# A change to a kernel

A Trainium2 kernel in raw Bass. Each change is traced through the code before it is run; then its result is given, and at the end why.

## The inputs

From the reference program:

~~~python
kernel_name = 'mk_perceiver_d1_seqx_r2_20d557'
~~~

The reference program's inputs, by name, type and shape:

~~~text
x: float32 [128, 32, 512]
ctx_1024: float32 [128, 257, 512]
mask_BxSxS2_ik0: int32 [128, 32, 257]
L0_xattn_Wq: float32 [512, 512]
L0_xattn_bq: float32 [512]
L0_xattn_Wk: float32 [512, 512]
L0_xattn_bk: float32 [512]
L0_xattn_Wv: float32 [512, 512]
L0_xattn_bv: float32 [512]
L0_xattn_Wo: float32 [512, 512]
L0_xattn_bo: float32 [512]
L0_attn_Wqkv: float32 [1536, 512]
L0_attn_Wout: float32 [512, 512]
L0_ffn_W: float32 [8, 512, 512]
L0_ffn_b: float32 [8, 512]
L0_ffn_logits: float32 [8]
L0_ffn_u: float32 [8]
~~~

## The kernel

This version passes the check below. Parts that the changes do not touch are left out, as marked.

~~~python
import math
from contextlib import ExitStack
import concourse.bass as bass
from concourse import mybir
F32 = mybir.dt.float32
F32R = mybir.dt.float32r
I32 = mybir.dt.int32
U32 = mybir.dt.uint32
ALU = mybir.AluOpType
ACT = mybir.ActivationFunctionType
AX = mybir.AxisListType
P = 128
B, S, D, H = 128, 32, 512, 16
DK = D // H
KEYS = 257
NK = KEYS - 1
C = D // P
HG = P // DK
TOK = B * S
SUP = 512
NSUP = TOK // SUP
TILES = SUP // P
# ... lines 23 to 25 left out
SCALE = float(DK) ** -0.5
# ... lines 27 to 29 left out
def wait(eng, sem, value):
    if not (isinstance(value, int) and value <= 0):
        eng.wait_ge(sem, value)
def product3(eng, out, w_hi, w_lo, m_hi, m_lo):
    last = None
    for c in range(C):
        for k, (w, m) in enumerate(((w_hi, m_hi), (w_hi, m_lo), (w_lo, m_hi))):
            last = eng.matmul(out, w(c), m(c), start=(c == 0 and k == 0), stop=(c == C - 1 and k == 2))
    return last
def inverse_deviation(dve, x, w, step_sem, base, tiles=range(TILES)):
    stats, mv, small = w["stats"], w["mv"], w["small"]
    span = slice(tiles[0], tiles[-1] + 1)
# ... lines 42 to 53 left out
    dve.tensor_scalar(y.bitcast(I32), v.bitcast(I32), -0.5, MAGIC, ALU.mult, ALU.add).then_inc(step_sem, 1)
    for k in range(NEWTON):
        dve.wait_ge(step_sem, base + (4 + 3 * k))
        dve.scalar_tensor_tensor(t2, v, -0.5, y, ALU.mult, ALU.mult).then_inc(step_sem, 1)
        dve.wait_ge(step_sem, base + (5 + 3 * k))
        dve.tensor_tensor(t2, t2, y, ALU.mult).then_inc(step_sem, 1)
        dve.wait_ge(step_sem, base + (6 + 3 * k))
        dve.scalar_tensor_tensor(y, t2, 1.5, y, ALU.add, ALU.mult).then_inc(step_sem, 1)
def normalise(dve, x, xn, w, done, step_sem, base, tiles=range(TILES)):
    dve.wait_ge(step_sem, base + LN_STEPS)
    for t in tiles:
        i = dve.tensor_scalar(xn[:, t, :], x[:, t, :], w["mv"][:, t, 0:1], w["small"][:, 1, t:t + 1],
                              ALU.subtract, ALU.mult)
    i.then_inc(done, 1)
def layer_norm(dve, x, xn, w, done, step_sem, base, tiles=range(TILES)):
# ... lines 69 to 73 left out
def split_context(dve, w, p, par, h):
    raw = w["ctx"][:, par, h]
    keys = slice(h * NK, (h + 1) * NK)
# ... lines 77 to 88 left out
def self_weight_high(act, w, n):
    act.wait_ge(w["w_in"][n], 16)
    act.copy(w["c_hi"][n].rearrange("p c n -> p (c n)"),
             w["staging"][n].rearrange("p c n -> p (c n)")).then_inc(w["w_hi_done"], 1)
def self_weight_low(dve, w, n):
    dve.wait_ge(w["w_hi_done"], n + 1)
    dve.tensor_tensor(w["c_lo"][n].rearrange("p c n -> p (c n)"), w["staging"][n].rearrange("p c n -> p (c n)"),
                      w["c_hi"][n].bitcast(F32).rearrange("p c n -> p (c n)"),
                      ALU.subtract).then_inc(w["w_lo_done"], 1)
def phase_a(nc, io, w, scr):
    with ExitStack() as ctx:
        def sb(name, shape, dt=F32):
            return ctx.enter_context(nc.sbuf_tensor("a_" + name, shape, dt))
        def sem(name):
            return ctx.enter_context(nc.semaphore("a_" + name))
        raw = sb("raw", [P, 4, C, D])
        wq_hi = sb("wq_hi", [P, C, D], F32R)
        wq_lo = sb("wq_lo", [P, C, D], F32R)
# ... lines 107 to 110 left out
        x = sb("x", [P, 2, TILES, D])
# ... lines 112 to 115 left out
        ps = ctx.enter_context(nc.psum_tensor("a_ps", [P, 8, 512], F32))
        PROJ, TRN, VL = (0, 1), (2, 3, 4, 5), 6
# ... lines 118 to 133 left out
        def _(sp):
            def load(s, par):
                wait(sp, transposed, 4 * (s - 1))
# ... lines 137 to 184 left out
        def _(act):
            def high(s, par, c):
                act.wait_ge(transposed, s * 4 + (c + 1))
                if c == 0:
                    wait(act, q_mm, (s - 1) * 4)
                act.copy(xt_hi[:, par, c, :], ps[:, TRN[c], :]).then_inc(xt_hi_done, 1)
            def weight(k):
                act.wait_ge(weights_in[k], 16)
                act.copy(hi[k][:], raw[:, k]).then_inc(hi_done, 1)
            def step(s, par, norm=True, turn=True):
                if isinstance(s, int) and s < 2:
                    weight((2, 1)[s])
                for g in range(C):
                    act.wait_ge(q_mm, s * 4 + (g + 1))
                    if g == 0:
                        wait(act, q_stored[par], stored_before(s))
                    act.activation(q[:, par, :, g, :], ps[:, PROJ[g % 2], :].rearrange("p (a t) -> p a t", t=64),
                                   ACT.Identity, bias=bqs[:, g:g + 1], scale=SCALE).then_inc(q_evac, 1)
# ... lines 203 to 205 left out
            def select():
# ... lines 207 to 209 left out
                act.activation(pick[:, 1, :], pick[:, 6, :], ACT.Ln, scale=-1.0).then_inc(pick_act, 1)
                act.wait_ge(pick_dve, 2)
                act.activation(pick[:, 4, :], pick[:, 0, :], ACT.Exp, bias=pick[:, 3, 0:1],
# ... lines 213 to 225 left out
        def _(dve):
# ... lines 227 to 231 left out
            def lows(s, par, chunks=range(C)):
                for c in chunks:
                    dve.wait_ge(xt_hi_done, s * 4 + (c + 1))
                    dve.tensor_tensor(xt_lo[:, par, c, :], ps[:, TRN[c], :], xt_hi[:, par, c, :].bitcast(F32),
# ... lines 236 to 243 left out
            def last_values():
                dve.wait_ge(vl_mm, 1)
                for g in range(C):
                    i = dve.tensor_scalar(w["v_last"][:, :, g], ps[:, VL, g * B:(g + 1) * B], bv[:, g:g + 1],
                                          None, ALU.add)
                i.then_inc(vl_done, 1)
            def largest_logit():
# ... lines 251 to 253 left out
                dve.tensor_scalar(pick[:, 3, 0:1], pick[:, 2, 0:1], -1.0, None, ALU.mult).then_inc(pick_dve, 1)
            def select():
# ... lines 256 to 263 left out
                dve.max_index(w["choice"][:], best[:], pick[:, 4, :]).then_inc(pick_dve, 1)
# ... lines 265 to 270 left out
            dve.tensor_scalar(bqs[:], bq[:], SCALE, None, ALU.mult).then_inc(bqs_done, 1)
# ... lines 272 to 287 left out
        def _(pe):
            def turn_chunk(s, par, c):
                if c == 0:
                    pe.wait_ge(xn_done, s + 1)
                wait(pe, xt_lo_done, s * 4 + (c - 3))
                for t in range(TILES):
                    i = pe.transpose(ps[:, TRN[c], t * P:(t + 1) * P], x[:, par, t, c * P:(c + 1) * P],
                                     w["ident"][:])
                i.then_inc(transposed, 1)
            def step(s, par, norm=True, turn=True):
                pe.wait_ge(xt_lo_done, s * 4 + 4)
                for g in range(C):
                    wait(pe, q_evac, s * 4 + (g - 1))
                    product3(pe, ps[:, PROJ[g % 2], :],
# ... lines 302 to 306 left out
            def last_values():
                pe.wait_ge(weights_in[2], 16)
                pe.wait_ge(last_in, 16)
                for g in range(C):
                    for c in range(C):
                        i = pe.matmul(ps[:, VL, g * B:(g + 1) * B], raw[:, 2, c, g * P:(g + 1) * P],
# ... lines 313 to 328 left out
def phase_b(nc, io, w, scr):
    with ExitStack() as ctx:
        def sb(name, shape, dt=F32):
            return ctx.enter_context(nc.sbuf_tensor("b_" + name, shape, dt))
        def sem(name):
            return ctx.enter_context(nc.semaphore("b_" + name))
# ... lines 335 to 339 left out
        mask = sb("mask", [P, 2, 2, KEYS])
# ... lines 341 to 344 left out
        pr = sb("pr", [P, 2, C, KEYS])
# ... lines 346 to 348 left out
        pt = sb("pt", [P, 2, 2, D])
# ... lines 350 to 352 left out
        x = sb("x", [P, D])
        x2 = w["row"]
        bo = sb("bo", [P, D])
        gate = sb("gates", [1, 2 * C])
        one = sb("one", [P, 1])
        ps = ctx.enter_context(nc.psum_tensor("b_ps", [P, 8, 512], F32))
        PROJ, SC, PT, OUT = (0, 1), (2, 3, 4), (5, 6), 7
# ... lines 360 to 367 left out
        sc_mm, masked, exp_done = sem("sc_mm"), sem("masked"), sem("exp_done")
        inv_done, norm_done = sem("inv_done"), sem("norm_done")
        pt_mm, pt_evac = sem("pt_mm"), sem("pt_evac")
        pv_mm, o_done = sem("pv_mm"), sem("o_done")
# ... lines 372 to 375 left out
        def bank(g, h, par):
            return SC[(h * C + g + (2 if par else 0)) % 3]
        FIRST, LAST = 1, PAIRS // 2 - 1
        @block.sync
        def _(sp):
            def load_ctx(p, par):
                wait(sp, cx_done, (p - 1) * 2)
                load_context(sp, io, w, p, par)
            def load_small(p, par):
                wait(sp, mask_ready, p)
                for j in range(HG):
                    sp.dma_start(mask_raw[j * S:(j + 1) * S], io["mask"][p]).then_inc(mask_in, 16)
                wait(sp, qb_ready, (p - 1) * 8)
                sp.dma_start(qt[:, par], scr["q_pairs"][p]).then_inc(q_in[par], 16)
            def residual_in(k):
                wait(sp, x2_done, k)
# ... lines 392 to 415 left out
            sp.wait_ge(x2_stored, 16 * TILES)
# ... lines 417 to 420 left out
            sp.dma_start(w["staging"][0], io["wqkv"][0]).then_inc(w["w_in"][0], 16)
            sp.wait_ge(pv_mm, (PAIRS - 1) * 2)
            sp.dma_start(w["staging"][1], io["wqkv"][1]).then_inc(w["w_in"][1], 16)
            result_out(QUADS - 1)
        @block.gpsimd
        def _(pool):
            def expand(p, par, h, nth):
                if h == 0:
                    pool.wait_ge(q_in[par], nth * 16)
                wait(pool, sc_mm, (p * 2 + (h - 1)) * 4)
                for j in range(HG):
                    r = slice(j * DK, (j + 1) * DK)
                    pool.tensor_tensor(qb_hi[r, h, :, r], qt[r, par, :, h * S:(h + 1) * S],
                                       one[r].unsqueeze(1).to_broadcast([DK, C, S]), ALU.mult).then_inc(qb_hi_done, 1)
                for j in range(HG):
                    r = slice(j * DK, (j + 1) * DK)
                    pool.wait_ge(qb_hi_done, (p * 2 + h) * 4 + (j + 1))
                    pool.tensor_tensor(qb_lo[r, h, :, r], qt[r, par, :, h * S:(h + 1) * S],
# ... lines 439 to 455 left out
        def _(act):
            def step(p, par, attend=True, project=True, ahead=True):
                def evac(n):
# ... lines 459 to 461 left out
                    if n < 4:
                        if n == 0:
                            wait(act, sc_mm, (p - 1) * 8)
                        act.activation(kt_hi[:, par, n, :, 0:NK], ps[:, PROJ[n % 2], :].rearrange(
                            "p (h k) -> p h k", h=2), ACT.Identity, bias=w["bk"][:, n:n + 1]).then_inc(k_hi_done, 1)
                    else:
                        if n == 4:
                            wait(act, pv_mm, (p - 1) * 2)
                            if isinstance(p, int) and p == 1:
                                act.wait_ge(w["q_stored"][1], 16 * (NSUP // 2))
                        act.copy(v[:, par, n - 4, :], ps[:, PROJ[n % 2], :]).then_inc(v_done, 1)
                def exps(h, groups):
                    if not attend:
                        return
                    b = (p - 1) * 2 + h
                    if groups[0] == 0:
                        wait(act, pt_mm, (b - 1) * 2)
                    for g in groups:
                        act.wait_ge(masked, b * 4 + (g + 1))
                        act.activation(pr[:, h, g, :], sm[:, h, g, :], ACT.Exp, bias=low[:, h, g:g + 1],
                                       scale=-1.0, accum_out=rsum[:, h, g:g + 1]).then_inc(exp_done, 1)
                def pt_out(h):
# ... lines 484 to 486 left out
                    for kc in range(2):
                        act.wait_ge(pt_mm, b * 2 + (kc + 1))
                        if kc == 0:
                            wait(act, pv_mm, b - 1)
                        act.copy(pt[:, h, kc, :], ps[:, PT[kc], :]).then_inc(pt_evac, 1)
                for n in range(4):
                    evac(n)
                    exps(*SCORES_AFTER[n])
# ... lines 495 to 513 left out
        def _(dve):
            def split(p, par, h):
                if h == 0:
                    wait(dve, proj_mm, (p - 1) * 8)
# ... lines 518 to 522 left out
            def step(p, par, attend=True, project=True, ahead=True):
                def mask_rows(h, groups):
# ... lines 525 to 527 left out
                    if groups[0] == 0:
                        if h == 0:
                            dve.wait_ge(mask_ready, p)
                        wait(dve, exp_done, (b - 1) * 4)
                    for g in groups:
                        dve.wait_ge(sc_mm, b * 4 + (g + 1))
                        dve.memset(gate[:, h * C + g:h * C + g + 1], 0.0)
                        dve.tensor_tensor_reduce(sm[:, h, g, :], ps[:, bank(g, h, par), 0:KEYS],
                                                 mask[:, 1 - par, h, :], -1.0, FAR, ALU.add, ALU.min,
                                                 low[:, h, g:g + 1]).then_inc(masked, 1)
                def k_low(n):
# ... lines 539 to 541 left out
                    dve.scalar_tensor_tensor(kt_lo[:, par, n, :, 0:NK], ps[:, PROJ[n % 2], :].rearrange(
                        "p (h k) -> p h k", h=2), w["bk"][:, n:n + 1], kt_hi[:, par, n, :, 0:NK].bitcast(F32),
                        ALU.add, ALU.subtract).then_inc(k_done, 1)
                def norm(h):
# ... lines 546 to 548 left out
                    dve.wait_ge(exp_done, b * 4 + 4)
                    dve.reciprocal(rinv[:, h, :], rsum[:, h, :]).then_inc(inv_done, 1)
                    dve.wait_ge(inv_done, b + 1)
                    for g in range(C):
                        i = dve.tensor_scalar(pr[:, h, g, 0:NK], pr[:, h, g, 0:NK], rinv[:, h, g:g + 1], None,
                                              ALU.mult)
                    i.then_inc(norm_done, 1)
                def out(h):
# ... lines 557 to 559 left out
                    at = (2 * (1 - par) + h) * S
                    dve.wait_ge(pv_mm, b + 1)
                    dve.tensor_tensor(ot[:, :, at:at + S], ps[:, OUT, 0:P].rearrange("p (g q) -> p g q", g=C),
                                      w["v_last"][:, b, :].unsqueeze(2).to_broadcast([P, C, S]),
                                      ALU.add).then_inc(o_done, 1)
                def quad_out():
                    k = p // 2 - 1 if isinstance(p, int) else loop[0]
                    dve.wait_ge(o_done, k * 4 + 4)
                    wait(dve, op_mm, k)
# ... lines 569 to 577 left out
                    wait(dve, x2_stored, k * 16)
                    dve.wait_ge(op_mm, k + 1)
                    dve.tensor_tensor(x2[:], ps[:, OUT, :], x[:], ALU.add).then_inc(x2_done, 1)
                for n in range(4):
                    k_low(n)
                    mask_rows(*SCORES_AFTER[n])
                    if n == 0 and project:
                        dve.wait_ge(mask_in, p * 64 + 64)
                        dve.tensor_scalar(mask[:, par], mask_raw[:], 0.0, MASKED, ALU.is_equal,
                                          ALU.mult).then_inc(mask_ready, 1)
# ... lines 588 to 601 left out
            bk_cols = w["bk"][:].unsqueeze(2).unsqueeze(3).to_broadcast([P, C, 2, 2])
# ... lines 603 to 619 left out
        def _(pe):
            def step(p, par, attend=True, project=True, ahead=True):
                def project_block(n):
# ... lines 623 to 626 left out
                    if n < 2:
                        wait(pe, v_done, p * 4 + (n - 1))
# ... lines 629 to 632 left out
                    out = ps[:, PROJ[n % 2], :]
                    if n < 4:
                        r = slice(n * P, (n + 1) * P)
                        i = product3(pe, out, lambda c: w["wk_hi"][:, c, r], lambda c: w["wk_lo"][:, c, r],
                                     lambda c: cx_hi[:, par, c, :], lambda c: cx_lo[:, par, c, :])
                    else:
                        r = slice((n - 4) * P, (n - 3) * P)
# ... lines 640 to 642 left out
                def scores(h, groups):
                    if not attend:
                        return
                    b = (p - 1) * 2 + h
                    if groups[0] == 0:
                        pe.wait_ge(qb_ready, b * 4 + 4)
                        if h == 0:
                            pe.wait_ge(k_done, p * 4)
                    for g in groups:
                        first = par == 0 and h == 0 and g == 0
                        wait(pe, masked, b * 4 if first else b * 4 + (g - 2))
                        out = ps[:, bank(g, h, par), 0:KEYS + 1]
                        k_hi, k_lo = kt_hi[:, 1 - par, g, h, :], kt_lo[:, 1 - par, g, h, :]
                        pe.matmul(out, qb_hi[:, h, g, :], k_hi, start=True, stop=False)
                        pe.matmul(out, qb_hi[:, h, g, :], k_lo, start=False, stop=False)
                        pe.matmul(out, qb_lo[:, h, g, :], k_hi, start=False, stop=True).then_inc(sc_mm, 1)
                def transposes(h):
# ... lines 660 to 663 left out
                    for kc in range(2):
                        wait(pe, pt_evac, b * 2 + (kc - 1))
                        for g in range(C):
                            i = pe.transpose(ps[:, PT[kc], g * P:(g + 1) * P], pr[:, h, g, kc * P:(kc + 1) * P],
                                             w["ident"][:])
                        i.then_inc(pt_mm, 1)
                def values(h):
                    if not attend:
                        return
                    b = (p - 1) * 2 + h
                    pe.wait_ge(pt_evac, b * 2 + 2)
                    pe.wait_ge(v_done, p * 4)
                    wait(pe, o_done, b)
                    if par == 1 and h == 0:
                        wait(pe, x2_done, p // 2 if isinstance(p, int) else loop[0])
                    for g in range(C):
                        for kc in range(2):
                            for j in range(HG):
                                f = g * P + j * DK
                                i = pe.matmul(ps[j * DK:(j + 1) * DK, OUT, g * S:(g + 1) * S],
                                              v[:, 1 - par, 2 * h + kc, f:f + DK],
                                              pt[:, h, kc, f:f + DK], start=(kc == 0), stop=(kc == 1))
                    i.then_inc(pv_mm, 1)
                def out_projection():
                    k = p // 2 - 1 if isinstance(p, int) else loop[0]
                    pe.wait_ge(ot_done, k + 1)
                    product3(pe, ps[:, OUT, :], lambda c: ot_hi[:, c, :], lambda c: ot_lo[:, c, :],
                             lambda c: w["wo_hi"][:, c, :], lambda c: w["wo_lo"][:, c, :]).then_inc(op_mm, 1)
                for n in range(4):
                    project_block(n)
                    scores(*SCORES_AFTER[n])
                transposes(0)
                project_block(4)
                values(0)
                project_block(5)
                transposes(1)
                project_block(6)
                values(1)
                project_block(7)
                if attend and par == 0:
                    out_projection()
            loop = [None]
            step(0, 0, attend=False)
            pe.wait_ge(bk_ready, 4)
            step(1, 1)
            step(2, 0)
            with pe.Fori(FIRST, LAST) as i:
                loop[0] = i
                step(i * 2 + 1, 1)
                step(i * 2 + 2, 0)
            step(PAIRS - 1, 1)
            step(PAIRS, 0, project=False)
def phase_c(nc, io, w, scr):
    with ExitStack() as ctx:
        def sb(name, shape, dt=F32):
            return ctx.enter_context(nc.sbuf_tensor("c_" + name, shape, dt))
        def sem(name):
            return ctx.enter_context(nc.semaphore("c_" + name))
        w_hi = [w["c_hi"][0], w["c_hi"][1], sb("wv_hi", [P, C, D], F32R)[:], sb("wout_hi", [P, C, D], F32R)[:],
                w["wo_hi"][:]]
# ... lines 724 to 743 stand in the diff
        zeroed = sem("zeroed")
        step2, xn2_done = w["ln2_step"], w["xn2_done"]
        step3, xn3_done = sem("ln3_step"), sem("xn3_done")
# ... lines 747 to 754 stand in the diff
        block = ctx.enter_context(nc.Block())
        TURN3 = 7
        LAST = NSUP - 1
        def half_tiles(h):
# ... lines 759 to 765 stand in the diff
            with eng.Fori(2, NSUP - 1) as s:
                step(s)
            step(NSUP - 1, more=False)
        @block.sync
        def _(sp):
            def load_xl(s):
                wait(sp, t2_mm, s * 4)
                sp.dma_start(xl, scr["x2_sup"][s]).then_inc(xl_in, 16)
            def load_res(s):
                wait(sp, stored, s * 16)
                sp.dma_start(res, scr["x2_sup"][s]).then_inc(res_in, 16)
            def store(s):
                sp.wait_ge(y_done, s * 4 + 4)
                sp.dma_start(io["out"][s], res).then_inc(stored, 16)
            def step(s, prev=True, more=True):
                if more:
                    load_xl(s + 1)
                if prev:
                    store(s - 1)
                load_res(s)
            sp.dma_start(w["staging"][2], io["wqkv"][2]).then_inc(w_in[2], 16)
            sp.dma_start(w["staging"][3], io["wout"]).then_inc(w_in[3], 16)
# ... lines 788 to 794 stand in the diff
            for h in range(2):
                sp.wait_ge(y_done, (NSUP - 1) * 4 + 2 * (h + 1))
                sp.dma_start(io["out"][NSUP - 1][:, 2 * h:2 * h + 2], res[:, 2 * h:2 * h + 2]).then_inc(stored, 16)
            sp.wait_ge(stored, 16 * (NSUP + 1))
        @block.gpsimd
        def _(pool):
            for g in range(C):
                pool.memset(qb[:, g], 0.0).then_inc(zeroed, 1)
            pool.memset(causal[:], E_HIGH).then_inc(consts, 1)
            pool.memset(ones[:], 1.0).then_inc(consts, 1)
            pool.wait_ge(consts, 2)
            pool.affine_select(out=causal[:], in_=causal[:], compare_op=ALU.is_ge, fill=0.0, base=0,
                               pattern=[[1, P]], channel_multiplier=-1).then_inc(consts, 1)
            pool.wait_ge(consts, 3)
            blocks = causal[:].rearrange("p (b q) -> p b q", q=S)
# ... lines 810 to 816 stand in the diff
                                   ALU.add).then_inc(xb_done, 1)
# ... lines 818 to 823 stand in the diff
                                       xt3_hi[:, :, t * P:(t + 1) * P].bitcast(F32), ALU.subtract).then_inc(o_lo, 1)
                for t in range(TILES):
                    pool.wait_ge(den_done, s * 16 + (4 * t + 4))
                    pool.wait_ge(o_raw, s * 4 + (t + 1))
                    o = ot[:, t % 2].rearrange("p c q -> p (c q)")
                    pool.tensor_tensor(o, o, rden[:, t % 2],
                                       ALU.mult).then_inc(o_done, 1)
                    o_low(t)
            steps(pool, step)
            for h in range(2):
                pool.wait_ge(xn3_done, LAST + (h + 1))
                half = res[:, 2 * h:2 * h + 2]
                pool.tensor_tensor(half, half, bf[:].unsqueeze(1).to_broadcast([P, 2, D]),
                                   ALU.add).then_inc(xb_done, 1)
        @block.scalar
        def _(act):
            def high(s, c, mm, hi_sem, hi, free, count):
                act.wait_ge(mm, s * 4 + (c + 1))
                if c == 0:
                    wait(act, free, count)
                act.copy(hi[:, c, :], ps[:, TRN[c % 2], :]).then_inc(hi_sem, 1)
            def step(s, prev=True, more=True):
                def evac(n):
                    act.wait_ge(qkv_mm, s * 12 + (n + 1))
                    bank = ps[:, PROJ[n % 2], :]
                    if n < 4:
                        if n == 0:
                            wait(act, pv_mm, s * 16)
                        if not prev:
# ... lines 853 to 860 stand in the diff
                        i = act.copy(v[:, n - 8, :], bank)
                    i.then_inc(qkv_evac, 1)
                def o_out(t):
                    act.wait_ge(pv_mm, s * 16 + (4 * t + 4))
                    wait(act, o_lo, s * 4 + (t - 1))
                    act.copy(ot[:, t % 2].rearrange("p c q -> p (c q)"), ps[:, OT[t % 2], :]).then_inc(o_raw, 1)
                def o_high(t):
                    act.wait_ge(o_done, s * 4 + (t + 1))
                    if t == 0:
                        wait(act, ffn_mm, s * 4)
                    act.copy(xt3_hi[:, :, t * P:(t + 1) * P], ot[:, t % 2]).then_inc(o_hi, 1)
                for n in range(12):
                    evac(n)
                    if prev and 0 <= n - TURN3 < C:
                        high(s - 1, n - TURN3, t3_mm, t3_hi, xt3_hi, out_mm, s * 4)
                    if not prev and n in (3, 7):
                        self_weight_high(act, w, 3 + (n == 7))
# ... lines 878 to 896 stand in the diff
            self_weight_high(act, w, 2)
            steps(act, step)
            act.wait_ge(out_mm, NSUP * 4)
            for h in range(2):
                for c in range(C):
                    act.wait_ge(t3_mm, (LAST + h) * 4 + (c + 1))
                    act.copy(xt3_hi[:, c, half_columns(h)], ps[:, TRN[c % 2], half_columns(h)]).then_inc(t3_hi, 1)
        @block.vector
        def _(dve):
            def ln2(s):
                dve.wait_ge(xl_in, s * 16 + 16)
                layer_norm(dve, xl, xl, w, xn2_done, step2, s * LN_STEPS)
            def ln3(s):
                dve.wait_ge(x3_done, s * 4 + 4)
                wait(dve, t3_mm, s * 4)
                layer_norm(dve, res, xn3, w, xn3_done, step3, s * LN_STEPS)
            def half_low(h):
                for c in range(C):
                    dve.wait_ge(t3_hi, (LAST + h) * 4 + (c + 1))
                    dve.tensor_tensor(xt3_lo[:, c, half_columns(h)], ps[:, TRN[c % 2], half_columns(h)],
                                      xt3_hi[:, c, half_columns(h)].bitcast(F32), ALU.subtract).then_inc(t3_lo, 1)
            def half_ln3(h):
                layer_norm(dve, res, xn3, w, xn3_done, step3, (LAST + h) * LN_STEPS, half_tiles(h))
            def low(s, c, hi_sem, lo_sem, hi, lo):
                dve.wait_ge(hi_sem, s * 4 + (c + 1))
                dve.tensor_tensor(lo[:, c, :], ps[:, TRN[c % 2], :], hi[:, c, :].bitcast(F32),
                                  ALU.subtract).then_inc(lo_sem, 1)
            def ffn_add(s, t):
                if t == 0:
                    dve.wait_ge(xb_done, s + 1)
                dve.wait_ge(ffn_mm, s * 4 + (t + 1))
                dve.tensor_tensor(res[:, t, :], ps[:, PROJ[t % 2], :], res[:, t, :], ALU.add).then_inc(y_done, 1)
            def step(s, prev=True, more=True):
                def divide(n):
                    t, g = n // 4, n % 4
                    if g == 0:
                        dve.wait_ge(pv_mm, s * 16 + (n + C))
# ... lines 934 to 944 stand in the diff
                    ln2(s + 1)
                if not prev:
                    self_weight_low(dve, w, 3)
                    self_weight_low(dve, w, 4)
                if prev:
                    for c in range(C):
                        low(s - 1, c, t3_hi, t3_lo, xt3_hi, xt3_lo)
                for t in range(TILES):
                    if prev:
                        ffn_add(s - 1, t)
# ... lines 955 to 966 stand in the diff
                    dve.wait_ge(out_mm, s * 4 + (t + 1))
                    dve.tensor_tensor(res[:, t, :], ps[:, PROJ[t % 2], :], res[:, t, :],
                                      ALU.add).then_inc(x3_done, 1)
                    if t == 1 and not more:
                        dve.wait_ge(x3_done, s * 4 + 2)
                        wait(dve, t3_mm, s * 4)
                        half_ln3(0)
            for c in range(C):
                low(0, c, t2_hi, t2_lo, xt2_hi, xt2_lo)
            self_weight_low(dve, w, 2)
            steps(dve, step)
            half_low(0)
            dve.wait_ge(x3_done, NSUP * 4)
            half_ln3(1)
            for h in range(2):
                if h:
                    half_low(h)
                dve.wait_ge(xb_done, LAST + (h + 1))
                for t in half_tiles(h):
                    dve.wait_ge(ffn_mm, LAST * 4 + (t + 1))
                    dve.tensor_tensor(res[:, t, :], ps[:, PROJ[t % 2], :], res[:, t, :], ALU.add).then_inc(y_done, 1)
        @block.tensor
        def _(pe):
            def turn_chunk(s, c, x, ready, mm, lo_sem):
                if c == 0:
                    pe.wait_ge(ready, s + 1)
                if c >= 2:
                    wait(pe, lo_sem, s * 4 + (c - 1))
                for t in range(TILES):
                    i = pe.transpose(ps[:, TRN[c % 2], t * P:(t + 1) * P], x[:, t, c * P:(c + 1) * P],
                                     w["ident"][:])
                i.then_inc(mm, 1)
            def tile_product(s, t, x_hi, x_lo, n, mm, done, before, count):
                if t < 2:
                    pe.wait_ge(before, count + (t - 1))
                else:
                    pe.wait_ge(done, s * 4 + (t - 1))
                r = slice(t * P, (t + 1) * P)
                product3(pe, ps[:, PROJ[t % 2], :], lambda c: x_hi[:, c, r], lambda c: x_lo[:, c, r],
                         lambda c: w_hi[n][:, c, :], lambda c: w_lo[n][:, c, :]).then_inc(mm, 1)
            def step(s, prev=True, more=True):
                pe.wait_ge(t2_lo, s * 4 + 4)
                for n in range(12):
                    if not prev and n in (0, 8):
                        pe.wait_ge(w_lo_done, 2 + n // 8)
                    if n >= 2:
                        pe.wait_ge(qkv_evac, s * 12 + (n - 1))
                    else:
                        wait(pe, x3_done, s * 4 + (n - 1))
                    out = ps[:, PROJ[n % 2], :]
                    if n < 8:
                        r = slice((n % 4) * P, (n % 4 + 1) * P)
                        i = product3(pe, out, lambda c: w_hi[n // 4][:, c, r], lambda c: w_lo[n // 4][:, c, r],
                                     lambda c: xt2_hi[:, c, :], lambda c: xt2_lo[:, c, :])
                    else:
                        r = slice((n - 8) * P, (n - 7) * P)
                        i = product3(pe, out, lambda c: xt2_hi[:, c, r], lambda c: xt2_lo[:, c, r],
                                     lambda c: w_hi[2][:, c, :], lambda c: w_lo[2][:, c, :])
                    i.then_inc(qkv_mm, 1)
                    if prev and 0 <= n - TURN3 < C:
                        turn_chunk(s - 1, n - TURN3, xn3, xn3_done, t3_mm, t3_lo)
                if prev:
                    pe.wait_ge(t3_lo, s * 4)
                for t in range(TILES):
                    if prev:
                        tile_product(s - 1, t, xt3_hi, xt3_lo, 4, ffn_mm, y_done, qkv_evac, s * 12 + 12)
                    if more:
# ... lines 1034 to 1067 stand in the diff
                    pe.wait_ge(o_lo, s * 4 + (t + 1))
                    if prev:
                        tile_product(s, t, xt3_hi, xt3_lo, 3, out_mm, x3_done, y_done, s * 4)
                    else:
                        tile_product(s, t, xt3_hi, xt3_lo, 3, out_mm, x3_done, qkv_evac, s * 12 + 12)
            for c in range(C):
                turn_chunk(0, c, xl, xn2_done, t2_mm, t2_lo)
            steps(pe, step)
            for h in range(2):
                pe.wait_ge(xn3_done, LAST + (h + 1))
                for c in range(C):
                    wait(pe, t3_lo, (LAST + h) * 4 + (c - 1))
                    for t in half_tiles(h):
                        i = pe.transpose(ps[:, TRN[c % 2], t * P:(t + 1) * P], xn3[:, t, c * P:(c + 1) * P],
                                         w["ident"][:])
                    i.then_inc(t3_mm, 1)
                pe.wait_ge(t3_lo, (LAST + h) * 4 + 4)
                for t in half_tiles(h):
                    tile_product(LAST, t, xt3_hi, xt3_lo, 4, ffn_mm, y_done, x3_done, NSUP * 4)
def program(nc, io):
    scr_q = nc.dram_tensor("q_scratch", [PAIRS, P, C * 64], F32, kind="Internal").ap()
    scr_x2 = nc.dram_tensor("x2_scratch", [QUADS, P, D], F32, kind="Internal").ap()
    scr = {
        "q": scr_q.rearrange("(s a) p n -> s a p n", s=NSUP),
        "q_pairs": scr_q.rearrange("a p (g t) -> a p g t", g=C),
        "x2": scr_x2,
        "x2_sup": scr_x2.rearrange("(s t) p n -> s p t n", s=NSUP),
    }
    with ExitStack() as ctx:
        def sb(name, shape, dt=F32):
            return ctx.enter_context(nc.sbuf_tensor(name, shape, dt))
        def sem(name):
            return ctx.enter_context(nc.semaphore(name))
        w = {"ident": sb("ident", [P, P]), "choice": sb("choice", [1, OPS], U32),
             "split_hi": sb("split_hi", [P, 2, C, SUP], F32R), "split_lo": sb("split_lo", [P, 2, C, SUP], F32R),
             "stats": sb("stats", [P, TILES, 6]), "mv": sb("mv", [P, TILES, 2]),
             "small": sb("small", [P, 3, TILES]), "gate": sb("gate", [1, 1])}
        for name in ("wk", "wv", "wo"):
            for part in ("hi", "lo"):
                w[f"{name}_{part}"] = sb(f"{name}_{part}", [P, C, D], F32R)
        raw = sb("raw", [P, 2, 2 * C * KEYS])
        w["ctx"] = raw[:].rearrange("p a (h c k) -> p a h c k", h=2, c=C)
        w["xl"], w["res"] = (raw[:, k, 0:TILES * D].rearrange("p (t n) -> p t n", n=D) for k in range(2))
        w["c_hi"], w["c_lo"] = ((w[f"wk_{part}"][:], w[f"wv_{part}"][:]) for part in ("hi", "lo"))
        w["v"] = sb("v", [P, 2, 4, D])
        w["row"] = sb("row", [P, D])
        w["staging"] = (w["res"], w["v"][:, 0])
        for name in ("ident_ready", "cx_hi_done", "cx_done", "xl_in", "xn2_done", "ln2_step", "w_hi_done",
                     "w_lo_done", "x2_stored"):
# ... lines 1117 to 1119 left out
        w["w_in"] = [sem(f"w_in{n}") for n in range(5)]
# ... lines 1121 to 1126 left out
def kernel(**inputs):
# ... lines 1128 to 1132 left out
    arrays = {
        "x": a["x"].reshape(TOK, D),
        "ctx": ctx.reshape(B, KEYS, C, P).transpose(0, 3, 2, 1),
        "ctx_last": ctx[:, NK].reshape(B, C, P).transpose(2, 1, 0),
        "mask": a["mask_BxSxS2_ik0"].reshape(PAIRS, 2, S, KEYS).transpose(0, 2, 1, 3),
        "wqkv": a["L0_attn_Wqkv"].reshape(3, D, D).transpose(0, 2, 1),
        "wout": a["L0_attn_Wout"].T,
        "W": a["L0_ffn_W"], "b": a["L0_ffn_b"],
# ... lines 1141 to 1151 left out
    out = nc.dram_tensor("out_dram", (TOK, D), F32, kind="ExternalOutput").ap()
    io = dict(t)
    io["x"] = t["x"].rearrange("(s t p) n -> s t p n", s=NSUP, t=TILES)
    io["x_tiles"] = t["x"].rearrange("(k p) n -> k p n", p=P)
    io["out"] = out.rearrange("(s t p) n -> s p t n", s=NSUP, t=TILES)
    io["wqkv"] = t["wqkv"].rearrange("m (c p) n -> m p c n", p=P)
    io["W"] = t["W"].rearrange("m (c p) n -> m p c n", p=P)
    io["wout"] = t["wout"].rearrange("(c p) n -> p c n", p=P)
    for n in ("Wq", "Wk", "Wv", "Wo"):
        io[n] = t[n].rearrange("(c p) n -> p c n", p=P)
    program(nc, io)
    r = run_bass_kernel_spmd(nc, [arrays], core_ids=[0])
    return r.results[0]["out_dram"].reshape(B, S, D)
~~~

## The check

Each version is built for the chip and then run in the instruction-level simulator with its race detector on. The run must end, and the outputs must be finite and agree with the reference within bounds. A version can fail by a data race, a semaphore race, a deadlock, NaN or inf, wrong values, a read of memory that it has not written, or a refusal by the build. The simulator fills memory that was never written with NaN and refuses most reads of bytes that still belong to an earlier tile.

## Change 1, to the kernel above

~~~diff
--- before.py
+++ after.py
@@ -724,20 +724,25 @@
         w_lo = [w["c_lo"][0], w["c_lo"][1], sb("wv_lo", [P, C, D], F32R)[:], sb("wout_lo", [P, C, D], F32R)[:],
                 w["wo_lo"][:]]
         xl, res = w["xl"], w["res"]
-        xn3 = sb("xn3", [P, TILES, D])
+        xn3 = sb("xn3", [P, TILES, D])[:]
         (xt2_hi, xt2_lo), (xt3_hi, xt3_lo) = ((w["split_hi"][:, k], w["split_lo"][:, k]) for k in range(2))
-        qb = sb("qb", [P, C, TILES, SUP])
+        BT = P // S
+        qb = sb("qb", [P, C, TILES * BT, P])
         k, v = w["v"][:, 0], w["v"][:, 1]
-        pr = sb("pr", [P, 4, SUP])
+        ex = sb("ex", [P, H, S])
+        pr = (sb("pr", [P, H, P]), xn3.rearrange("p t (h q) -> p (t h) q", q=P))
         rden = sb("rden", [P, 2, SUP])
         ot = sb("ot", [P, 2, C, P])
         E_LOW, E_HIGH = math.exp(-10.0), math.exp(10.0)
         causal = sb("causal", [P, P])
+        seen = sb("seen", [P, S])
+        pool_gate = sb("pool_gate", [1, 1])
         ones = sb("ones", [P, DK])
         bf = w["row"]
         ps = ctx.enter_context(nc.psum_tensor("c_ps", [P, 8, 512], F32))
         PROJ, TRN, SC, OT, DEN = (0, 1), (2, 3), (4, 5), (6, 2), (7, 3)
-        w = dict(w, c_hi=w_hi, c_lo=w_lo, staging=w["staging"] + (v, pr[:], xn3[:]))
+        w = dict(w, c_hi=w_hi, c_lo=w_lo, staging=w["staging"] + (
+            v, pr[0][:].rearrange("p (c h) q -> p c (h q)", c=C), xn3))
         w_in, w_lo_done = w["w_in"], w["w_lo_done"]
         bf_in, xl_in, res_in, stored = sem("bf_in"), w["xl_in"], sem("res_in"), sem("stored")
         consts = sem("consts")
@@ -747,8 +752,11 @@
         t2_mm, t2_hi, t2_lo = sem("t2_mm"), sem("t2_hi"), sem("t2_lo")
         t3_mm, t3_hi, t3_lo = sem("t3_mm"), sem("t3_hi"), sem("t3_lo")
         qkv_mm, qkv_evac = sem("qkv_mm"), sem("qkv_evac")
-        sc_mm, exp_done, pr_done, pv_mm, den_done = (
-            sem(n) for n in ("sc_mm", "exp_done", "pr_done", "pv_mm", "den_done"))
+        sc_mm, exp_done, clipped, pr_dve = (
+            sem(n) for n in ("sc_mm", "exp_done", "clipped", "pr_dve"))
+        pr_act = sem("pr_act")
+        pv_mm, den_done = sem("pv_mm"), sem("den_done")
+        pr_zero = sem("pr_zero")
         o_raw, o_done, o_hi, o_lo = (sem(n) for n in ("o_raw", "o_done", "o_hi", "o_lo"))
         out_mm, x3_done, xb_done, ffn_mm, y_done = (
             sem(n) for n in ("out_mm", "x3_done", "xb_done", "ffn_mm", "y_done"))
@@ -759,7 +767,9 @@
             return range(2 * h, 2 * h + 2)
         def half_columns(h):
             return slice(2 * h * P, (2 * h + 2) * P)
-        LAG = 3
+        def spread(copy, b, t):
+            r = slice(b * S, (b + 1) * S)
+            return copy(pr[t % 2][r, :, r], ex[r])
         def steps(eng, step):
             step(0, prev=False)
             step(1)
@@ -788,7 +798,7 @@
             chosen = sp.alloc_register("chosen")
             sp.reg_load(chosen, w["choice"][0:1, 0:1])
             choice = sp.snap(chosen, min_val=0, max_val=OPS - 1)
-            sp.dma_start(xn3[:], io["W"][choice]).then_inc(w_in[4], 16)
+            sp.dma_start(xn3, io["W"][choice]).then_inc(w_in[4], 16)
             sp.wait_ge(w["x2_stored"], 16 * QUADS)
             sp.dma_start(bf[:], io["b"][choice].partition_broadcast(P)).then_inc(bf_in, 16)
             steps(sp, step)
@@ -810,7 +820,13 @@
             pool.affine_select(out=blocks, in_=blocks, compare_op=ALU.is_ge, fill=0.0, base=0,
                                pattern=[[-S, P // S], [0, S]], channel_multiplier=1).then_inc(consts, 1)
             pool.wait_ge(consts, 4)
+            for b in range(BT):
+                r = slice(b * S, (b + 1) * S)
+                pool.tensor_copy(seen[r], causal[r, r]).then_inc(consts, 1)
+            pool.wait_ge(consts, 8)
             pool.wait_ge(bf_in, 16)
+            pool.wait_ge(w_lo_done, 5)
+            pool.memset(pr[0][:], 0.0).then_inc(pr_zero, 1)
             def add_bias(s):
                 pool.wait_ge(xn3_done, s + 1)
                 pool.tensor_tensor(res, res, bf[:].unsqueeze(1).to_broadcast([P, TILES, D]),
@@ -818,6 +834,9 @@
             def step(s, prev=True, more=True):
                 if prev:
                     add_bias(s - 1)
+                    pool.wait_ge(t3_mm, s * 4)
+                    pool.tensor_tensor(pool_gate[:], ones[0:1, 0:1], ones[0:1, 0:1], ALU.mult)
+                pool.memset(xn3, 0.0).then_inc(pr_zero, 1)
                 def o_low(t):
                     pool.wait_ge(o_hi, s * 4 + (t + 1))
                     pool.tensor_tensor(xt3_lo[:, :, t * P:(t + 1) * P], ot[:, t % 2],
@@ -853,8 +872,8 @@
                             act.wait_ge(zeroed, n + 1)
                         for j in range(HG):
                             r = slice(j * DK, (j + 1) * DK)
-                            i = act.activation(qb[r, n, :, j * P:(j + 1) * P],
-                                               bank[r].rearrange("p (t q) -> p t q", q=P), ACT.Copy, scale=SCALE)
+                            i = act.activation(qb[r, n, :, j * S:(j + 1) * S],
+                                               bank[r].rearrange("p (u q) -> p u q", q=S), ACT.Copy, scale=SCALE)
                     elif n < 8:
                         i = act.copy(k[:, n - 4, :], bank)
                     else:
@@ -878,19 +897,28 @@
                 if more:
                     for c in range(C):
                         high(s + 1, c, t2_mm, t2_hi, xt2_hi, qkv_mm, s * 12 + 12)
-                if not prev:
-                    act.wait_ge(w_lo_done, 4)
-                for n in range(16):
-                    act.wait_ge(sc_mm, s * 16 + (n + 1))
-                    wait(act, pv_mm, s * 16 + (n - 3))
-                    act.activation(pr[:, n % 4, :], ps[:, SC[n % 2], :], ACT.Exp).then_inc(exp_done, 1)
-                    if n == 12:
-                        o_high(0)
-                    if n % 4 == 3 and n > 4:
-                        o_out(n // 4 - 1)
+                def exps(t):
+                    act.wait_ge(sc_mm, s * 4 + (t + 1))
+                    wait(act, pr_dve, s * 4 + t)
+                    act.activation(ex[:].rearrange("p h q -> p (h q)"), ps[:, SC[t % 2], :],
+                                   ACT.Exp).then_inc(exp_done, 1)
+                    if t == 0:
+                        act.wait_ge(pr_zero, s + 2)
+                    act.wait_ge(clipped, s * 4 + (t + 1))
+                    wait(act, pv_mm, s * 16 + (4 * t - 4))
+                    for b in range(BT - 1):
+                        spread(act.copy, b, t).then_inc(pr_act, 1)
+                exps(0)
+                exps(1)
+                o_out(0)
+                exps(2)
+                o_out(1)
+                exps(3)
+                o_high(0)
+                o_out(2)
                 o_high(1)
+                o_out(3)
                 o_high(2)
-                o_out(3)
                 o_high(3)
             for c in range(C):
                 high(0, c, t2_mm, t2_hi, xt2_hi, None, 0)
@@ -934,11 +962,15 @@
                         wait(dve, o_done, s * 4 + (t - 1))
                     dve.reciprocal(rden[:, t % 2, g * P:(g + 1) * P],
                                    ps[:, DEN[t % 2], g * P:(g + 1) * P]).then_inc(den_done, 1)
-                def mask(n):
-                    dve.wait_ge(exp_done, s * 16 + (n + 1))
-                    m = pr[:, n % 4, :].rearrange("p (j q) -> p j q", j=HG)
-                    dve.scalar_tensor_tensor(m, m, E_LOW, causal[:].unsqueeze(1).to_broadcast([P, HG, P]),
-                                             ALU.max, ALU.min).then_inc(pr_done, 1)
+                def mask(t):
+                    dve.wait_ge(exp_done, s * 4 + (t + 1))
+                    dve.scalar_tensor_tensor(ex[:], ex[:], E_LOW, seen[:].unsqueeze(1).to_broadcast([P, H, S]),
+                                             ALU.max, ALU.min).then_inc(clipped, 1)
+                    if t == 0:
+                        dve.wait_ge(pr_zero, s + 2)
+                    dve.wait_ge(clipped, s * 4 + (t + 1))
+                    wait(dve, pv_mm, s * 16 + (4 * t - 4))
+                    spread(dve.tensor_copy, BT - 1, t).then_inc(pr_dve, 1)
                 if prev:
                     ln3(s - 1)
                 if more:
@@ -955,12 +987,12 @@
                     if more:
                         low(s + 1, t, t2_hi, t2_lo, xt2_hi, xt2_lo)
                 if not prev:
-                    dve.wait_ge(consts, 4)
+                    dve.wait_ge(consts, 8)
+                mask(0)
+                mask(1)
                 for n in range(16):
-                    mask(n)
-                    if n >= LAG + C - 1:
-                        divide(n - LAG - C + 1)
-                for n in range(17 - LAG - C, 16):
+                    if n in (2, 6):
+                        mask(n // 4 + 2)
                     divide(n)
                 dve.wait_ge(res_in, s * 16 + 16)
                 for t in range(TILES):
@@ -1034,34 +1066,41 @@
                         turn_chunk(s + 1, t, xl, xn2_done, t2_mm, t2_lo)
                 def values(n):
                     t, g = n // 4, n % 4
-                    pe.wait_ge(pr_done, s * 16 + (n + 1))
                     if g == 0:
+                        pe.wait_ge(pr_act, s * 12 + (3 * t + 3))
+                        pe.wait_ge(pr_dve, s * 4 + (t + 1))
                         wait(pe, o_raw, s * 4 + (t - 1))
                         wait(pe, den_done, s * 16 + (4 * t - 4))
                         if t == 1 and more:
                             pe.wait_ge(t2_lo, s * 4 + 8)
                     for j in range(HG):
                         r = slice(j * DK, (j + 1) * DK)
-                        m = pr[:, g, j * P:(j + 1) * P]
+                        m = pr[t % 2][:, g * HG + j, :]
                         pe.matmul(ps[r, OT[t % 2], g * P:(g + 1) * P],
                                   v[:, t, g * P + j * DK:g * P + (j + 1) * DK], m, start=True, stop=True)
                     for j in range(HG):
                         r = slice(j * DK, (j + 1) * DK)
-                        m = pr[:, g, j * P:(j + 1) * P]
+                        m = pr[t % 2][:, g * HG + j, :]
                         i = pe.matmul(ps[r, DEN[t % 2], g * P:(g + 1) * P], ones[:], m, start=True, stop=True)
                     i.then_inc(pv_mm, 1)
                 pe.wait_ge(qkv_evac, s * 12 + 12)
                 if not prev:
-                    pe.wait_ge(consts, 4)
-                for n in range(16):
-                    t, g = n // 4, n % 4
-                    wait(pe, exp_done, s * 16 + (n - 1))
-                    pe.matmul(ps[:, SC[n % 2], :], k[:, g, t * P:(t + 1) * P], qb[:, g, t, :],
-                              start=True, stop=True).then_inc(sc_mm, 1)
-                    if n >= LAG:
-                        values(n - LAG)
-                for n in range(16 - LAG, 16):
-                    values(n)
+                    pe.wait_ge(consts, 8)
+                def scores(t):
+                    wait(pe, exp_done, s * 4 + (t - 1))
+                    for g in range(C):
+                        for b in range(BT):
+                            i = pe.matmul(ps[b * S:(b + 1) * S, SC[t % 2], g * P:(g + 1) * P],
+                                          k[:, g, t * P + b * S:t * P + (b + 1) * S], qb[:, g, t * BT + b, :],
+                                          start=True, stop=True)
+                    i.then_inc(sc_mm, 1)
+                scores(0)
+                scores(1)
+                for t in range(TILES):
+                    for g in range(C):
+                        values(t * C + g)
+                    if t + 2 < TILES:
+                        scores(t + 2)
                 if not prev:
                     pe.wait_ge(w_lo_done, 5)
                 for t in range(TILES):
~~~

### Trace

1. The diff, hunk by hunk.
 - Allocations: `xn3` becomes an AP; `qb` is [P, C, 16, 128]; new `ex` [P,16,32]; `pr` is a pair (new buffer `pr[0]` [P,16,128], and a view of `xn3`); new `seen` and `pool_gate`; staging 3 and 4 are views of `pr[0]` and `xn3`.
 - Semaphores: `clipped`, `pr_dve`, `pr_act`, `pr_zero` added, `pr_done` gone; `exp_done` and `sc_mm` now count 4 per step.
 - `LAG` replaced by `spread`.
 - Pool: `seen` copies, memset of `pr[0]`, and per step a `t3_mm` wait, a gate op and a memset of `xn3`.
 - ACT: qb layout, `exps(t)`, order of `o_out`/`o_high`.
 - DVE: `mask(t)` clips `ex` and spreads block 3.
 - PE: 16 small matmuls per tile for scores, `values` reads `pr[t % 2]`, waits on `pr_act` and `pr_dve`.

2. Space. `qb` keeps 4*4*512*4 = 32 KiB. `pr` was 4*512*4 = 8 KiB and `pr[0]` is 16*128*4 = 8 KiB. Additions are `ex` 2 KiB, `seen` 128 B, `pool_gate` 4 B. Growth is about 2.1 KiB per partition; the total cannot be formed from the printed lines.

3. Shapes. `xn3` [P,4,512] rearranged "p t (h q) -> p (t h) q" with q=128 gives [P,16,128]. Staging 3 is "p (c h) q -> p c (h q)" with c=4: [P,4,512]. `spread` writes `pr[r, :, r]`, [32,16,32], from `ex[r]`, [32,16,32]. `seen[r]` is [32,32] from `causal[r, r]`. All match.

4. Does the scores product fit the layout? In qb, `qb[r, n, :, j*S:(j+1)*S]` with [32, 16, 32] receives `bank[r]` as u=16, q=32. For unit u = t*4+b, column j*32+q holds head j of chunk n. The K slice `k[:, g, t*P+b*S: ...]` has 32 keys, so output partitions b*32..+31, columns g*128 + j*32 + q. Thus `ex` head index h = g*4+j, query q. Zeros: `memset(qb[:, g])` covers all, and writes go only to r × column block j, so off-head entries stay 0. K=128, M=32, output starts 0/32/64/96: legal column tiles.

5. PSUM bits. Each matmul has start=True, stop=True; a single matmul does not accumulate, so clearing bits harms nothing. Column tiles may share a bank on different partitions; all have the same full row extent. In `values` the output `ps[r, OT..]` is of the same kind. Contraction is over 128 keys of the tile, with `pr` block diagonal, so zeros off the diagonal are needed. `m` is `pr[t%2][:, g*4+j, :]`, 128 queries of head g*4+j, matching ex.

6. Is the mask right? Before, max(exp, E_LOW) then min with `causal`, where `causal` was E_HIGH in allowed cells and 0 elsewhere, with zero outside blocks. Now `seen` is the diagonal block, 32x32 per partition group. Partition is key, column is query; the block content is identical. Off-block cells come from the memset. The Pool copies read partitions 32b..32b+31 of `causal`, after `consts` reaches 4. `consts` increments: 2, 3, 4, then four copies to 8. Waits are for 8. Wait counts of 4 by ACT were `w_lo_done, 4` only. All closed.

7. Who zeroes `pr[0]`, and after what? Staging 3 (wout) lives in `pr[0]`, loaded by SP and read by ACT's `self_weight_high(3)` and DVE's `self_weight_low(3)`. Pool waits `w_lo_done >= 5`, and low 4 is the fifth (0,1,2,3,4), so both buffers are free: lows follow highs via `w_hi_done`. Does that wait deadlock? Lows 3 and 4 run on DVE in step 0 before `mask`, with `prev=False`; ACT highs run at n=3 and n=7 of evac. They need `w_in[3]`, `w_in[4]` from SP, which come early. Pool's earlier `zeroed` memsets precede this wait, so evac 0..3 can proceed. Evac 4 needs nothing from Pool. In DVE step 0, `ln2(1)` needs `xl_in` 32: SP `load_xl(1)` waits `t2_mm` 4 at step 0, raised by PE's turn chunks of 0 ahead of its steps. SP waits `x2_stored` before `steps`, satisfied from phase B. No cycle here. Pool step 0 then memsets `xn3`: `pr_zero` 2.

8. Per-step `xn3` reuse, step s≥1. DVE `ln3(s-1)` waits `x3_done >= s*4`, and `t3_mm`, count (s-1)*4, then writes `xn3`. Previous readers of `xn3` as `pr[1]` are `values` for t=1 and t=3 of step s-1. `x3_done` s*4 follows `out_mm` of all tiles, which PE issues after all `values` of that step, and matmuls complete in order. Closed. Previous writers of `pr[1]` are Pool's memset (the spreads waited `pr_zero`), ACT spreads (PE waited `pr_act`) and DVE. Closed by `pr_act`, PE, `out_mm`, `x3_done`.

9. Pool memset of `xn3` at step s: `add_bias(s-1)` waits `xn3_done >= s`; then `t3_mm >= s*4` says PE finished transposes for s-1. `t3_mm` is 4 per step, so s*4 covers step s-1. The gate op in between reads `ones` and writes `pool_gate`, harmless; `ones` was written by Pool on core 0 earlier, with `consts` waited. `pool_gate` is rewritten each step after step 0 by the same queue, with no semaphore of its own. The memset of `xn3` behind it raises `pr_zero`, and Pool's waits for `den_done` and `o_raw` before the next gate op follow from that; the kernel's DVE `gate` memset likewise has a counted and waited instruction behind it. Who needs the memset at the next? ACT and DVE wait `pr_zero >= s+2`: memset `pr[0]` is 1, step 0's is 2, step s gives s+2. Right.

10. When does `t=0` in `exps` wait: before the spread into `pr[0]`; later t=1 writes on the same queues inherit it. `xn3` write at step s must wait on the readers of step s-1's `pr[1]`: Pool has `xn3_done >= s`, DVE after step 8. Good. In step s, zeros persist in `pr[1]` for t=1 and t=3 since spreads hit only diagonals. `pr[0]` diagonals only: zero persists throughout.

11. `pr` slot waits. ACT `pv_mm >= s*16 + 4t - 4`: t=2 needs s*16+4, values of tile 0 done. t=3 needs +8, tile 1 done. t=1 needs s*16; t=0 needs s*16-4, while tile 2 of the previous step, the last `pr[0]` reader, finishes at (s-1)*16+12 = s*16-4. Right. DVE uses the same counts.

12. `ex`, single slot. ACT writes exps(t) after `pr_dve >= s*4+t`, DVE's own last read of tile t-1, and its own copies of tile t-1 preceded on the ACT queue. Is the ACT read-then-write ordered? Strict FIFO engine, WAR. DVE clip waits `exp_done`, writes in place, `clipped`; ACT and DVE spread wait on `clipped`. DVE's clip of t+1 waits `exp_done` of t+1, issued after ACT's copies. ACT copies of tile t finish before the exp t+1 completes. Closed. Counts: `pr_act` 3 per tile, 12 per step; `s*12 + 3t+3` right. `pr_dve` `s*4+t+1` right.

13. Quadrants: copies for b=3 start at partition 96 on input and output, one tensor; legal. `seen` read: both in partition 0 start. ACT copy of quadrant blocks legal.

14. SC banks. PE scores(t) waits `exp_done >= s*4+t-1`: t=2 needs tile 0's exp; t=0 at s needs s*4-1, tile 2 of the previous step, bank 4. Right. OT is (6,2), DEN (7,3), shared with TRN (2,3). Tile 1 at banks 2 and 3 waits `t2_lo >= s*4+8` when `more`. When not more: t3 lows of s-1 done, PE waited `t3_lo`. Next use of TRN after tile 3's banks 2/3: `turn_chunk(s, 0, xn3...)` at step s+1, waits `xn3_done`, after x3 done, after o. `den_done` of tile 3: needed for `o_done`. Closed.

15. Deadlock order in attention. PE: scores 0, 1, values tile 0, scores 2, values tile 1, scores 3, values 2, values 3. DVE: mask(0), mask(1), divide 0, 1, mask(2), divide 2..5, mask(3), divide 6... ACT: exps(0), exps(1), o_out(0), exps(2), o_out(1), exps(3), o_high(0), ...
 mask(2) waits `exp_done` 3 → ACT exps(2) is after o_out(0), which waits `pv_mm` 4; PE tile 0 values need `pr_act` 3, `pr_dve` 1: available. divide(0) waits `pv_mm` n+C = 4. Good. Scores(2) waits `exp_done` 1. exps(2) needs `pr_dve` 2 (mask(1)) fine. Mask(3) at n=6: divides 4, 5 wait `pv_mm` 8, PE tile 1, requiring `o_raw >= s*4+0`, `pr` of tile 1: done. Exps(3) follows o_out(1): `pv_mm` 8 and `o_lo >= 0`. Good.
 PE tile 2 waits `o_raw` s*4+1, `den_done` +4: o_out(0) done. PE tile 3 waits `o_raw` 2, `den_done` 8: divide 6, 7 after mask(3). mask(3) requires exps(3), scores(3) after values tile 1. exps(3) waits clipped then `pv_mm` 8: ok. divide(8) waits `o_done` s*4+1 and `pv_mm` 12: Pool's `o_done` 1 needs `den_done` 4, `o_raw` 1.

16. Tail of ACT against Pool. Pool: o tile 0, `o_low(0)` waits `o_hi` 1, from o_high(0) after exps(3). Then o tile 1 after. o_out(2) waits `o_lo` s*4+1: o_high(0) precedes it. o_high(1) waits `o_done` 2, needs `den_done` 8. DVE divide(12) waits `o_done` 2; fine. o_out(3) waits `o_lo` 2: from o_high(1) issued before. o_high(2) waits `o_done` 3. No cycle. Does o_high(0) stall exps? No, exps(3) is earlier. o_high(0) waits `ffn_mm` s*4, PE issued earlier in the step.

17. Pool in step s holds on `t3_mm >= s*4` and then the memset. PE's chunks at n=7..10 need `t3_lo`, from DVE lows, ACT highs: none needs Pool's memset. `ffn_add` needs `xb_done`, given in `add_bias` before the wait. SP `store` needs `y_done`. Closed. In the last half passes, `half_ln3(0)` runs in step LAST with t==1 after `x3_done >= s*4+2`, writing `xn3` tiles 0,1 once out_mm 2 tiles are done; PE issued all `values` before `out_mm`, so reads of `pr[1]` ended. `t3_mm` wait s*4 fine. Pool's memset of LAST was seen by ACT/DVE through `pr_zero`.

18. Removed `act.wait_ge(w_lo_done, 4)` guarded `pr` as staging; Pool's wait for 5 plus `pr_zero >= 2` before the spreads replaces it. `ex` is its own buffer. The xn3 staging by reg-indexed DMA into an AP is of [P,4,512], same.

19. F32 operands. `pool.wait_ge(w_lo_done, 5)` also precedes `add_bias(0)`, in step 1. Race detector on zero memset versus ACT highs reading staging: low 4 waits `w_hi_done` 5. Closed. `qb` zero versus the strided writes: `zeroed` n+1 for chunk n stays. `qb` rewritten at evac 0 after `pv_mm >= s*16`, behind all scores on PE. Closed.

20. Forecast: no fault follows. The riskiest access is the memset of `xn3` as `pr[1]` between PE's transposes and the spreads; `pool.wait_ge(t3_mm, s * 4)` and `pr_zero, s + 2` close it. The remaining doubt lies in unseen lines and space. A pass is expected.

Verdict before the run: it passes the check (chance of passing: 83 in 100).

### Result

The version failed with a data race.

~~~text
RaceCondition: Single-core race (core 0)
WRITE(c_ex) without proper synchronization with prior op READ(c_ex) which is Activation instruction #1391, but this WRITE is only synchronized with Activation instructions through #1390.
Prior Instruction I-4549 : ACT TensorCopy wait:S[c_clipped]>=1 out=[dt.float32@c_pr_set:[[2048, 32], [128, 16], [1, 32]]] in=[dt.float32@c_ex_set:[[512, 32], [1, 512]]]  update:S[c_pr_act]++1
Current Instruction I-4554 : ACT Activation wait:S[c_pr_dve]>=1 out=[dt.float32@c_ex_set:[[512, 128], [1, 512]]] in=[dt.float32@c_ps_set+2560:[[4096, 128], [1, 512]], 0, 1, 0] func=ActivationFunctionType.Exp  update:S[c_exp_done]++1
~~~

## Trying a fix

The message pairs a read and a write of `c_ex` on ACT. The prior instruction, Activation #1391 (I-4549), is the block 0 `spread`, waiting on `c_clipped` >= 1. The current one, I-4554, is the next tile's Exp, waiting on `c_pr_dve` >= 1. That wait proves that DVE clipped and copied block 3; through `exp_done` it reaches ACT only up to #1390, the first Exp. Nothing makes the second Exp wait for ACT's three copies. Step 12 saw this pair and closed it by queue order, which the check does not accept. The change set it off by making `ex` a single slot guarded only by `wait(act, pr_dve, s * 4 + t)`. A repair can count the copies: `pr_act` >= s*12 + 3*t before each Exp. DVE's next clip is ordered through `exp_done`; a wait just before that clip in `mask` would come too late for the Exp.

~~~diff
--- before.py
+++ after.py
@@ -901,4 +901,5 @@
                     act.wait_ge(sc_mm, s * 4 + (t + 1))
                     wait(act, pr_dve, s * 4 + t)
+                    wait(act, pr_act, s * 12 + 3 * t)
                     act.activation(ex[:].rearrange("p h q -> p (h q)"), ps[:, SC[t % 2], :],
                                    ACT.Exp).then_inc(exp_done, 1)
~~~

Each tile raises `pr_act` by 3, so s*12 + 3*t covers every earlier copy out of `ex`, across steps too, and is skipped for the first tile. All counted copies stand earlier on ACT's queue, so no cycle arises, and uncounted increments follow the wait. No space is added. The remaining risk is a second race hidden by this early stop, most likely around `xn3` as `pr[1]` or in unseen lines; the printed waits appear to cover those. Chance of passing: 82 in 100.

The patched version passed the check.

The run confirms that an Exp ordered behind the counted copies satisfies the race detector, and the check found no second fault behind this one; the patched version was not run on a chip. The patch cures the fault with a true order and keeps every part of the change. It gives up any overlap of an Exp with the copies still reading `ex`.

## Why change 1 failed

The rule of the check behind the message is that a write over an earlier read must be covered by a wait or an explicit drain even when both are compute instructions of one engine, as here on ACT. Before the change no such pair of ACT's arose on `pr` within the attention loop: ACT wrote `pr[:, n % 4, :]`, DVE and PE read it, and `wait(act, pv_mm, s * 16 + (n - 3))` guarded its reuse.

The Trainium skill's PSUM page calls the ScalarE queue strict FIFO, and its VectorE page measures a same-engine read-after-write as unsafe. This pair is a write-after-read, and the run does not show whether a chip would be harmed by it.

The trace in hindsight. Step 12 reached the exact pair and closed it wrongly: "Is the ACT read-then-write ordered? Strict FIFO engine, WAR." It took queue order for completion order. It then added "ACT copies of tile t finish before the exp t+1 completes. Closed", which would not be enough for the Exp's own write, since the exp writes before it completes.

The printed code showed the gap. ACT's copies raise `pr_act`, and only PE waited on that, in `values`. PE's `scores(1)` is issued before any `values`, so the `sc_mm` wait of tile 1 adds nothing about the copies.

Step 20 named the `xn3` memset as the riskiest access and passed over the single-slot `ex`.

To carry over. When a change makes one engine both read a single-slot buffer and later overwrite it, trace which semaphore proves those reads complete. Another engine's semaphore covers them only if its chain starts at the last of them or after them, and strict FIFO issue alone does not satisfy this race detector for such a read and overwrite.
